# A change to a kernel

A Trainium2 kernel in Tile for eight cores. Each change is traced through the code before it is run; then its result is given, and at the end why.

## The inputs

From the reference program:

~~~python
kernel_name = 'mk_adj_preln_d2_adj_512_122af1'
def setup_float32(seed: int = 0):
    np.random.seed(seed)
    _w = jnp.asarray
    def _rec_inputs():
        import jax
        import jax.numpy as jnp
        _gk = jax.random.key(0)
        x = -0.0002928 + 1 * jax.random.normal(jax.random.fold_in(_gk, 1), (3327, 512), jnp.float32)
        _a = jax.random.bernoulli(jax.random.fold_in(_gk, 2), 0.00480914, (3327, 3327))
        _a = jnp.logical_or(_a, jnp.swapaxes(_a, -1, -2))
        _a = jnp.logical_or(_a, jnp.eye(3327, dtype=bool))
        _af = _a.astype(jnp.float32)
        _af = _af * jax.random.uniform(jax.random.fold_in(_gk, 3), (3327, 3327), jnp.float32, 0.05, 5.41998)
        adj = _af
        return x, adj
    x, adj = _rec_inputs()
    def _L0_gnn_setup():
        import jax, jax.numpy as jnp
        import numpy as np
        N = 8192
        D = 512
        key = jax.random.key(0)
        ks = jax.random.split(key, 6)
        s = 1.0 / np.sqrt(D)
        return {'x': jax.random.normal(ks[0], (N, D), jnp.float32), 'spatial_encoding': jax.random.normal(ks[1], (N, N), jnp.float32), 'edge_encoding': jax.random.normal(ks[2], (N, N), jnp.float32), 'Wq': jax.random.normal(ks[3], (D, D), jnp.float32) * s, 'bq': jnp.zeros((D,), jnp.float32), 'Wk': jax.random.normal(ks[4], (D, D), jnp.float32) * s, 'bk': jnp.zeros((D,), jnp.float32), 'Wv': jax.random.normal(ks[5], (D, D), jnp.float32) * s, 'bv': jnp.zeros((D,), jnp.float32)}
    _L0_gnn_all = _L0_gnn_setup()
    _L0_gnn_in = {k: v for k, v in _L0_gnn_all.items() if k in ('Wq', 'bq', 'Wk', 'bk', 'Wv', 'bv', )}
    del _L0_gnn_all
    def _L1_gnn_setup():
        import jax, jax.numpy as jnp
        import numpy as np
        N = 4096
        D_IN = 512
        D_OUT = 512
        key = jax.random.key(0)
        k1, k2, k3 = jax.random.split(key, 3)
        X = jax.random.normal(k1, (N, D_IN), dtype=jnp.float32)
        A = jax.random.uniform(k2, (N, N), dtype=jnp.float32)
        W = jax.random.normal(k3, (D_OUT, D_IN), dtype=jnp.float32) * (1.0 / np.sqrt(D_IN))
        return {'X': X, 'A': A, 'W': W}
    _L1_gnn_all = _L1_gnn_setup()
    _L1_gnn_in = {k: v for k, v in _L1_gnn_all.items() if k in ('W', )}
    del _L1_gnn_all
    return {
        "x": x,
        "adj": adj,
        "L0_gnn_Wq": _L0_gnn_in["Wq"],
        "L0_gnn_bq": _L0_gnn_in["bq"],
        "L0_gnn_Wk": _L0_gnn_in["Wk"],
        "L0_gnn_bk": _L0_gnn_in["bk"],
        "L0_gnn_Wv": _L0_gnn_in["Wv"],
        "L0_gnn_bv": _L0_gnn_in["bv"],
        "L1_gnn_W": _L1_gnn_in["W"],
    }
def setup_inputs():
    return {k: jnp.asarray(v).astype(jnp.bfloat16) for k, v in setup_float32(0).items()}
~~~

## The kernel

This version passes the check below.

~~~python
import concourse.bass as bass
from concourse import mybir
from concourse.masks import make_identity
BF = mybir.dt.bfloat16
F32 = mybir.dt.float32
AF = mybir.ActivationFunctionType
ALU = mybir.AluOpType
AX = mybir.AxisListType
P = 128
N = 3327
D = 512
KD = 4
NT = 26
MI = 416
EPS = 1e-5
GROUP = [list(range(8))]
ISZ = [128, 128, 128, 32]
IOF = [0, 128, 256, 384]
GA = [(0, 256), (256, 160)]
ZI = [[0, 1], [2, 3]]
def input_shard_spec():
    return {}
def jcol(n):
    if n < 24:
        return 128 * (3 * (n % 8) + n // 8)
    return 3072 if n == 24 else 3199
def kk(n):
    return 127 if n == 24 else 128
def kernel(tc, ins, outs):
    nc = tc.nc
    x, adj = ins["x"], ins["adj"]
    out = outs[0]
    scale = 1.0 / (float(D) ** 0.5)
    with (
        tc.sbuf_pool(name="big", bufs=1) as big,
        tc.sbuf_pool(name="cst", bufs=1) as cst,
        tc.sbuf_pool(name="wrk", bufs=2) as wrk,
        tc.psum_pool(name="ps", bufs=8) as ps,
        tc.manual_schedule(),
    ):
        def psum(shape, dt=F32):
            return ps.tile(shape, dt, tag="ps", name="pst")
        wq = cst.tile([P, KD, D], BF, name="wq", tag="W0")
        nc.sync.dma_start(out=wq[:], in_=ins["L0_gnn_Wq"][:, :].rearrange("(k p) d -> p k d", p=P))
        ident = cst.tile([P, P], BF, name="ident")
        make_identity(nc, ident[:])
        pid = nc.partition_id()
        xo = cst.tile([P, 4, D], BF, name="xo")
        nc.scalar.dma_start(out=xo[:, 0, :], in_=x[bass.ds(pid * 384, 128), :])
        nc.scalar.preload_act_table_set("natural_log_exp_and_others")
        wks = cst.tile([P, KD, 64], BF, name="wks", tag="WK")
        nc.sync.dma_start(out=wks[:], in_=ins["L0_gnn_Wk"][:, bass.ds(pid * 64, 64)].rearrange("(k p) d -> p k d", p=P))
        bq = cst.tile([P, KD], BF, name="bq")
        nc.sync.dma_start(out=bq[:], in_=ins["L0_gnn_bq"][:].rearrange("(k p) -> p k", p=P))
        nc.sync.dma_start(out=xo[:, 1:3, :], in_=x[bass.ds(pid * 384 + 128, 256), :].rearrange("(t p) d -> p t d", p=P))
        nc.sync.dma_start(out=xo[0:16, 3, :], in_=x[bass.ds(pid * 16 + 3072, 16), :])
        nc.sync.dma_start(out=xo[16:32, 3, :], in_=x[bass.ds(pid * 16 + 3199, 16), :])
        an = big.tile([P, 4, N], BF, name="an", tag="B")
        ccs = [(0, 768), (768, 768), (1536, 768), (2304, 1023)]
        def adjload(ci):
            c0, cw = ccs[ci]
            a = nc.sync.dma_start(
                out=an[:, 0:3, c0:c0 + cw],
                in_=adj[bass.ds(pid * 384, 384), c0:c0 + cw].rearrange("(t p) d -> p t d", p=P),
            )
            return a
        def adjload_rem():
            a = nc.sync.dma_start(out=an[0:16, 3, :], in_=adj[bass.ds(pid * 16 + 3072, 16), :])
            nc.sync.dma_start(out=an[16:32, 3, :], in_=adj[bass.ds(pid * 16 + 3199, 16), :])
            return a
        adjload(0)
        ones = cst.tile([P, 1], BF, name="ones")
        nc.vector.memset(ones[:], 1.0)
        onef = cst.tile([P, 1], F32, name="onef")
        nc.vector.memset(onef[:], 1.0)
        epst = cst.tile([P, 1], F32, name="epst")
        nc.vector.memset(epst[:], EPS)
        class LN:
            def __init__(self, src, n, dst):
                self.src, self.n, self.dst = src, n, dst
                self.st = wrk.tile([P, 6], F32, name="st", bufs=4)
                self.mv = wrk.tile([P, 2], F32, name="mv", bufs=4)
                self.rs = wrk.tile([P, 1], F32, name="rs", bufs=4)
                self.nb = wrk.tile([P, 1], F32, name="nb", bufs=4)
            def S(self):
                n = self.n
                nc.vector.bn_stats(out=self.st[:n], in_=self.src)
                nc.vector.bn_aggr(out=self.mv[:n], in_=self.st[:n])
            def R(self):
                n = self.n
                nc.scalar.activation(out=self.rs[:n], in_=self.mv[:n, 1:2], func=AF.Ln, bias=epst[:n])
                nc.scalar.activation(out=self.rs[:n], in_=self.rs[:n], func=AF.Exp, scale=-0.5)
            def N(self):
                n = self.n
                nc.vector.scalar_tensor_tensor(out=self.nb[:n], in0=self.mv[:n, 0:1], scalar=-1.0, in1=self.rs[:n], op0=ALU.mult, op1=ALU.mult)
                nc.scalar.activation(out=self.dst, in_=self.src, func=AF.Relu, scale=self.rs[:n], bias=self.nb[:n])
        ho = cst.tile([P, 4, D], BF, name="ho", tag="HO")
        hto = cst.tile([P, 3, KD, P], BF, name="hto", tag="W3")
        htor = cst.tile([P, KD, 32], BF, name="htor")
        hts = [big.tile([P, 8, D], BF, name=f"ht{s}", tag=f"A{s}") for s in range(3)]
        has = [big.tile([P, 8, D], BF, name=f"ha{s}", tag=f"H{s}") for s in range(3)]
        hr = big.tile([P, 2, D], BF, name="hr", tag="R0")
        at = big.tile([P, NT, MI], BF, name="at")
        gs = cst.tile([P, KD, D], BF, name="gs", tag="GS")
        gown = cst.tile([P, 320], BF, name="gown", tag="GO")
        nc.gpsimd.memset(gown[:], 0.0)
        gall = big.tile([P, 8, 320], BF, name="gall", tag="W1")
        crow = cst.tile([1, D], BF, name="crow")
        cb = cst.tile([P, KD], F32, name="cb")
        qts = [cst.tile([P, KD, w], BF, name=f"qt{g}", tag=f"Q{g}") for g, (_, w) in enumerate(GA)]
        sst = big.tile([P, NT, MI], F32, name="sst", tag="C")
        hrt = big.tile([P, 2, KD, P], BF, name="hrt", tag="R1")
        htcopy = []
        def hT_own(t):
            n = ISZ[t]
            pt = psum([P, KD, P], BF)
            for k in range(KD):
                nc.tensor.transpose(pt[:, k, :n], ho[:n, t, k * P:(k + 1) * P], ident[:n, :n])
            dst = hto[:, t] if t < 3 else htor[:]
            htcopy.append(nc.vector.tensor_copy(out=dst, in_=pt[:, :, :n]))
        def G():
            pg = psum([P, KD, 64])
            for m in range(KD):
                for k in range(KD):
                    nc.tensor.matmul(pg[:, m, :], lhsT=wq[:, k, m * P:(m + 1) * P], rhs=wks[:, k, :], start=(k == 0), stop=(k == KD - 1))
            pc = psum([1, 64])
            for k in range(KD):
                nc.tensor.matmul(pc[:], lhsT=bq[:, k:k + 1], rhs=wks[:, k, :], start=(k == 0), stop=(k == KD - 1))
            return pg, pc
        def gcopy(pg, pc):
            nc.vector.tensor_copy(out=gown[:, 0:256], in_=pg[:].rearrange("p a b -> p (a b)"))
            nc.vector.tensor_copy(out=gown[0:1, 256:320], in_=pc[:])
        def Gin():
            nc.vector.tensor_copy(out=gs[:].rearrange("p k (r f) -> p k r f", r=8), in_=gall[:, :, 0:256].rearrange("p r (k f) -> p k r f", k=KD))
        def Cin():
            nc.vector.tensor_copy(out=crow[:].rearrange("p (r f) -> p r f", r=8), in_=gall[0:1, :, 256:320])
        def cvec():
            pc = psum([P, KD])
            for m in range(KD):
                nc.tensor.matmul(pc[:, m:m + 1], lhsT=crow[:, m * P:(m + 1) * P], rhs=ones[0:1, :], start=True, stop=True)
            nc.vector.tensor_scalar(out=cb[:], in0=pc[:], scalar1=scale, scalar2=None, op0=ALU.mult)
        def qp(g, then=lambda: None):
            for m in range(KD):
                pq = psum([P, GA[g][1]])
                for k in range(KD):
                    w = gs[:, k, m * P:(m + 1) * P]
                    if g == 0:
                        nc.tensor.matmul(pq[:].rearrange("p (t i) -> p t i", t=2), lhsT=w, rhs=hto[:, 0:2, k, :], start=(k == 0), stop=(k == KD - 1))
                    else:
                        nc.tensor.matmul(pq[:, 0:P], lhsT=w, rhs=hto[:, 2, k, :], start=(k == 0), stop=(k == KD - 1))
                if g == 1:
                    for k in range(KD):
                        nc.tensor.matmul(pq[:, P:P + 32], lhsT=gs[:, k, m * P:(m + 1) * P], rhs=htor[:, k, :], start=(k == 0), stop=(k == KD - 1))
                if m == 0:
                    then()
                nc.scalar.activation(out=qts[g][:, m, :], in_=pq[:], func=AF.Identity, scale=scale, bias=cb[:, m:m + 1])
        def adjT(n, eng, defer=False):
            pa = psum([P, 2, 384], BF)
            for u in range(2):
                c0 = jcol(n + u)
                for i in range(3):
                    nc.tensor.transpose(pa[:, u, IOF[i]:IOF[i] + P], an[:, i, c0:c0 + P], ident[:])
            def copy():
                if eng == "a":
                    nc.scalar.copy(out=at[:, n:n + 2, 0:384], in_=pa[:])
                else:
                    nc.vector.tensor_copy(out=at[:, n:n + 2, 0:384], in_=pa[:])
            if defer:
                return copy
            copy()
        def adjT_rem():
            pa = psum([P, NT, 32], BF)
            for n in range(NT):
                c0 = jcol(n)
                nc.tensor.transpose(pa[:, n, :], an[:32, 3, c0:c0 + P], ident[:32, :32])
            nc.vector.tensor_copy(out=at[:, :, 384:416], in_=pa[:])
        def hT(n, k):
            if n < 24:
                return hts[n // 8][:, n % 8, k * P:(k + 1) * P]
            return hrt[:, n - 24, k, :]
        mxs = [cst.tile([P, 2, 256], BF, name="mx0"), cst.tile([P, 3, 160], BF, name="mx1")]
        def scores(g, n0, cnt):
            g0, w = GA[g]
            pS = psum([P, cnt, w])
            for u in range(cnt):
                for k in range(KD):
                    nc.tensor.matmul(pS[:, u, :], lhsT=hT(n0 + u, k), rhs=qts[g][:, k, :], start=(k == 0), stop=(k == KD - 1))
            dst = sst[:, n0:n0 + cnt, g0:g0 + w]
            nc.vector.scalar_tensor_tensor(out=dst, in0=at[:, n0:n0 + cnt, g0:g0 + w], scalar=2.0, in1=pS[:], op0=ALU.mult, op1=ALU.add)
            cp = nc.scalar.copy
            if n0 == 0:
                cp(out=mxs[g][:], in_=dst)
            else:
                sb = wrk.tile([P, cnt, w], BF, name="sb", tag="sb", bufs=3)
                cp(out=sb[:], in_=dst)
                flush_max(g)
                pend[g].append((cnt, sb))
        pend = [[], []]
        def flush_max(g):
            while pend[g]:
                cnt, sb = pend[g].pop()
                nc.vector.tensor_tensor(out=mxs[g][:, :cnt], in0=mxs[g][:, :cnt], in1=sb[:], op=ALU.max)
        mcs = cst.tile([P, 4], BF, name="mcs")
        mb = cst.tile([P, 1, MI], F32, name="mb", tag="MB")
        mbs = [mb[:, :, g0:g0 + w] for g0, w in GA]
        def max_f(g):
            flush_max(g)
            m = mxs[g]
            nc.vector.tensor_tensor(out=m[:, 0, :], in0=m[:, 0, :], in1=m[:, 1, :], op=ALU.max)
            if g == 1:
                nc.vector.tensor_tensor(out=m[:, 0, :], in0=m[:, 0, :], in1=m[:, 2, :], op=ALU.max)
        def max_t(g):
            w = GA[g][1]
            m = mxs[g]
            pm = psum([P, 2, P], BF)
            for q, i in enumerate(ZI[g]):
                z = ISZ[i]
                nc.tensor.transpose(pm[:z, q, :], m[:, 0, q * P:q * P + z], ident[:])
            if g == 0:
                nc.vector.reduce_max(out=mcs[:, 0:2], in_=pm[:], axis=AX.X)
            else:
                nc.vector.reduce_max(out=mcs[:, 2:3], in_=pm[:, 0, :], axis=AX.X)
                nc.vector.reduce_max(out=mcs[:32, 3:4], in_=pm[:32, 1, :], axis=AX.X)
        def max_b(g):
            pb = psum([P, GA[g][1]])
            for q, i in enumerate(ZI[g]):
                z = ISZ[i]
                nc.tensor.matmul(pb[:, q * P:q * P + z], lhsT=mcs[:z, i:i + 1].to_broadcast([z, P]), rhs=ident[:z, :z], start=True, stop=True)
            nc.scalar.copy(out=mbs[g][:, 0, :], in_=pb[:])
        pT = big.tile([P, NT, MI], BF, name="pT", tag="B")
        def expo(g, n0, cnt, eng=nc.vector):
            g0, w = GA[g]
            dd = wrk.tile([P, 2, 256], F32, name="dd", tag="dd", bufs=4)
            dv = dd[:].rearrange("p a b -> p (a b)")[:, :cnt * w].rearrange("p (a b) -> p a b", a=cnt)
            eng.tensor_tensor(out=dv, in0=sst[:, n0:n0 + cnt, g0:g0 + w], in1=mbs[g].to_broadcast([P, cnt, w]), op=ALU.subtract)
            nc.scalar.activation(out=pT[:, n0:n0 + cnt, g0:g0 + w], in_=dv, func=AF.Exp)
        SUB = [nc.vector, nc.gpsimd]
        GB = [(n, min(3, NT - n)) for n in range(0, NT, 3)]
        with tc.collective(replica_groups=GROUP, sems=8, shared_outs=[gall[:]] + [h[:] for h in hts] + [h[:] for h in has] + [hr[:]]) as cc:
            pw = psum([P, P])
            def warm(c):
                for _ in range(c):
                    nc.tensor.matmul(pw[:], lhsT=ident[:], rhs=ident[:], start=True, stop=True)
            warm(32)
            cc_inc = {}
            def send_hT(t):
                cc_inc["t", t] = cc.remote_dma_broadcast_einops(hts[t][:], hto[:, t].rearrange("p k i -> p (k i)"), remote_sem=cc.sems[t], repeat="R p f -> S p R f")
            L = [LN(xo[:ISZ[t], t, :], ISZ[t], ho[:ISZ[t], t, :]) for t in range(4)]
            L[0].S()
            L[0].R()
            L[0].N()
            gcopy(*G())
            gi = cc.remote_dma_broadcast_einops(gall[:], gown[:], remote_sem=cc.sems[7], repeat="R p f -> S p R f")
            L[1].S()
            L[1].R()
            warm(8)
            hT_own(0)
            send_hT(0)
            def after(i, *dmas):
                for d in dmas:
                    tc.add_manual_dep(d.ins, i.ins.name, mybir.DependencyInfo(mybir.DependencyClass.Sync, mybir.DependencyReason.DATA), reason="behind a send")
            after(htcopy[0], adjload(1), adjload(2), adjload(3))
            L[1].N()
            L[2].S()
            L[2].R()
            L[2].N()
            warm(16)
            hT_own(1)
            send_hT(1)
            cc.wait_inc(cc.sems[7], gi, acquire=[gall[:]])
            Gin()
            c0 = adjT(0, "v", True)
            adjT(8, "a")
            c16 = adjT(16, "v", True)
            hT_own(2)
            send_hT(2)
            Cin()
            c0()
            c16()
            after(htcopy[2], adjload_rem())
            qp(0, cvec)
            L[3].S()
            L[3].R()
            L[3].N()
            cc.wait_inc(cc.sems[0], cc_inc["t", 0], acquire=[hts[0][:]])
            scores(0, 0, 2)
            for s in range(3):
                adjT(8 * s + 2, "va"[s % 2])
            hT_own(3)
            ra = cc.remote_dma_broadcast_einops(hr[:, 0, :], ho[0:16, 3, :], remote_sem=cc.sems[6], repeat="R p f -> S (R p) f")
            rb = cc.remote_dma_broadcast_einops(hr[:, 1, :], ho[16:32, 3, :], remote_sem=cc.sems[6], repeat="R p f -> S (R p) f")
            hi = [cc.remote_dma_broadcast_einops(has[s][:], ho[:, s, :], remote_sem=cc.sems[3 + s], repeat="R p f -> S p R f") for s in range(3)]
            for s in range(1, 3):
                cc.wait_inc(cc.sems[s], cc_inc["t", s], acquire=[hts[s][:]])
            cc.wait_inc(cc.sems[6], ra + rb, acquire=[hr[:]])
            for s in range(3):
                cc.wait_inc(cc.sems[3 + s], hi[s], acquire=[has[s][:]])
        for s in range(3):
            adjT(8 * s + 4, "va"[s % 2])
        scores(0, 2, 2)
        qp(1)
        for s in range(3):
            adjT(8 * s + 6, "va"[s % 2])
        scores(0, 4, 2)
        adjT(24, "a")
        for n in range(6, 24, 2):
            if n == 20:
                for u in range(2):
                    pt = psum([P, KD, P], BF)
                    for k in range(KD):
                        nc.tensor.transpose(pt[:, k, :], hr[:, u, k * P:(k + 1) * P], ident[:])
                    nc.vector.tensor_copy(out=hrt[:, u], in_=pt[:])
            scores(0, n, 2)
        scores(0, 24, 2)
        adjT_rem()
        wown = cst.tile([P, D], BF, name="wown", tag="U1")
        nc.sync.dma_start(out=wown[0:64, :], in_=ins["L0_gnn_Wv"][bass.ds(pid * 64, 64), :])
        nc.sync.dma_start(out=wown[64:128, :], in_=ins["L1_gnn_W"][bass.ds(pid * 64, 64), :])
        wto = cst.tile([P, D], BF, name="wto", tag="U0")
        wta = cst.tile([P, 8, D], BF, name="wta", tag="GS")
        bv = cst.tile([P, D], BF, name="bv")
        nc.sync.dma_start(out=bv[:], in_=ins["L0_gnn_bv"][:].partition_broadcast(P))
        dg = cst.tile([P, 4, P], BF, name="dg")
        nc.gpsimd.memset(dg[:], 0.0)
        for t in range(3):
            nc.sync.dma_start(out=dg[:, t, :], in_=adj[bass.ds(pid * 384 + 128 * t, 128), bass.ds(pid * 384 + 128 * t, 128)])
        nc.sync.dma_start(out=dg[0:16, 3, 0:16], in_=adj[bass.ds(pid * 16 + 3072, 16), bass.ds(pid * 16 + 3072, 16)])
        nc.sync.dma_start(out=dg[16:32, 3, 16:32], in_=adj[bass.ds(pid * 16 + 3199, 16), bass.ds(pid * 16 + 3199, 16)])
        def wtrans():
            pw = psum([P, KD, P], BF)
            for k in range(KD):
                nc.tensor.transpose(pw[:, k, :], wown[:, k * P:(k + 1) * P], ident[:])
            nc.scalar.copy(out=wto[:], in_=pw[:].rearrange("p a b -> p (a b)"))
        def wT(which, k):
            return wta[:, :, k * P + which * 64:k * P + which * 64 + 64]
        for q, (n, c) in enumerate(GB):
            if q == 7:
                wtrans()
            scores(1, n, c)
            if q == 1:
                max_f(0)
            if q == 2:
                max_t(0)
            if q == 3:
                max_b(0)
            if q >= 4:
                expo(0, 2 * (q - 4), 2, SUB[q % 2])
        xb = cst.tile([P, 4, D], F32, name="xb")
        x1 = xb
        h1o = cst.tile([P, 4, D], BF, name="h1o", tag="W1")
        rz = cst.tile([P, 4], F32, name="rz")
        h1s = [big.tile([P, 8, D], BF, name=f"h1{s}", tag=f"A{s}") for s in range(3)]
        h1r = big.tile([P, 2, D], BF, name="h1r", tag="R1")
        uts = [cst.tile([P, KD, w], BF, name=f"ut{g}", tag=f"U{g}") for g, (_, w) in enumerate(GA)]
        def rowtile(main, rem, n):
            if n < 24:
                return main[n // 8][:, n % 8, :]
            return rem[:, n - 24, :]
        def prod(acc, main, rem, rhs, g, n, last):
            g0, w = GA[g]
            k_ = kk(n)
            r = rowtile(main, rem, n)
            for d in range(KD):
                nc.tensor.matmul(acc[d][:], lhsT=r[:k_, d * P:(d + 1) * P], rhs=rhs[:k_, n, g0:g0 + w], start=(n == 0), stop=last and n == NT - 1)
        def evac(acc, dst):
            for d in range(KD):
                if d % 2:
                    nc.vector.tensor_copy(out=dst[:, d, :], in_=acc[d][:])
                else:
                    nc.scalar.copy(out=dst[:, d, :], in_=acc[d][:])
        zs = cst.tile([P, MI], F32, name="zs", tag="MB")
        def zred(i):
            o, z = IOF[i], ISZ[i]
            nc.vector.reduce_sum(out=zs[:, o:o + z], in_=pT[:, 0:24, o:o + z].rearrange("p n i -> p i n"), axis=AX.X)
        def zsum(g):
            pz = psum([P, 2])
            for q, i in enumerate(ZI[g]):
                z = ISZ[i]
                nc.tensor.matmul(pz[:z, q:q + 1], lhsT=zs[:, IOF[i]:IOF[i] + z], rhs=onef[:], start=True, stop=False)
                for n in (24, 25):
                    k_ = kk(n)
                    nc.tensor.matmul(pz[:z, q:q + 1], lhsT=pT[:k_, n, IOF[i]:IOF[i] + z], rhs=ones[:k_], start=False, stop=(n == 25))
            for q, i in enumerate(ZI[g]):
                z = ISZ[i]
                nc.vector.reciprocal(out=rz[:z, i:i + 1], in_=pz[:z, q:q + 1])
        def outproj(g, i):
            z = ISZ[i]
            o = IOF[i] - GA[g][0]
            po = psum([P, D])
            for d in range(KD):
                nc.tensor.matmul(po[:z], lhsT=uts[g][:, d, o:o + z], rhs=wT(0, d), start=(d == 0), stop=(d == KD - 1))
            nc.vector.scalar_tensor_tensor(out=x1[:z, i, :], in0=po[:z], scalar=rz[:z, i:i + 1], in1=xb[:z, i, :], op0=ALU.mult, op1=ALU.add)
            l = LN(x1[:z, i, :], z, h1o[:z, i, :])
            l.S()
            l.R()
            return l
        with tc.collective(replica_groups=GROUP, sems=5, shared_outs=[wta[:]] + [h[:] for h in h1s] + [h1r[:]]) as cc:
            def send(dst, src, t):
                return cc.remote_dma_broadcast_einops(dst, src, remote_sem=cc.sems[t], repeat="R p f -> S p R f")
            def sendr(dst, src):
                a = cc.remote_dma_broadcast_einops(dst[:, 0, :], src[0:16, 3, :], remote_sem=cc.sems[3], repeat="R p f -> S (R p) f")
                b = cc.remote_dma_broadcast_einops(dst[:, 1, :], src[16:32, 3, :], remote_sem=cc.sems[3], repeat="R p f -> S (R p) f")
                return a + b
            acc = [psum([P, 256]) for _ in range(KD)]
            wi = send(wta[:], wto[:], 4)
            cc.wait_inc(cc.sems[4], wi, acquire=[wta[:]])
            jobs = [lambda n=n: expo(0, n, 2, SUB[n // 2 % 2]) for n in range(10, NT, 2)]
            for q, (n, c) in enumerate(GB):
                jobs.append(lambda n=n, c=c, q=q: expo(1, n, c, SUB[q % 3 == 2]))
            for n in range(NT):
                if n == 1:
                    max_f(1)
                if n == 5:
                    max_t(1)
                if n == 8:
                    max_b(1)
                if jobs and (n % 2 == 0 or n > 12):
                    jobs.pop(0)()
                prod(acc, has, hr, pT, 0, n, True)
            for j in jobs:
                j()
            zred(0)
            evac(acc, uts[0])
            zred(1)
            zred(2)
            zred(3)
            for i in range(4):
                z = ISZ[i]
                nc.gpsimd.tensor_tensor(out=xb[:z, i, :], in0=xo[:z, i, :], in1=bv[:z], op=ALU.add)
            acc = [psum([P, 160]) for _ in range(KD)]
            for n in range(NT):
                if n == 6:
                    zsum(0)
                if n == 8:
                    l0 = outproj(0, 0)
                    l1 = outproj(0, 1)
                    l0.N()
                    e0 = send(h1s[0][:], h1o[:, 0, :], 0)
                    l1.N()
                    e1 = send(h1s[1][:], h1o[:, 1, :], 1)
                prod(acc, has, hr, pT, 1, n, True)
            evac(acc, uts[1])
            zsum(1)
            l2 = outproj(1, 2)
            l3 = outproj(1, 3)
            l2.N()
            e2 = send(h1s[2][:], h1o[:, 2, :], 2)
            l3.N()
            e3 = sendr(h1r, h1o)
            for s, e in enumerate((e0, e1, e2)):
                cc.wait_inc(cc.sems[s], e, acquire=[h1s[s][:]])
            cc.wait_inc(cc.sems[3], e3, acquire=[h1r[:]])
        dj = cst.tile([P, 4], F32, name="dj")
        dm = wrk.tile([P, 4, P], F32, name="dm", tag="dd", bufs=4)
        nc.vector.tensor_tensor(out=dm[:], in0=dg[:], in1=ident[:].unsqueeze(1).to_broadcast([P, 4, P]), op=ALU.mult)
        nc.vector.reduce_sum(out=dj[:], in_=dm[:], axis=AX.X)
        dsc = cst.tile([P, 4], F32, name="dsc")
        nc.scalar.activation(out=dsc[:], in_=dj[:], func=AF.Ln, bias=1.0)
        nc.scalar.activation(out=dsc[:], in_=dsc[:], func=AF.Exp, scale=-0.5)
        zts = [cst.tile([P, KD, w], BF, name=f"zt{g}", tag=f"Q{g}") for g, (_, w) in enumerate(GA)]
        tpo = cst.tile([P, 4, D], BF, name="tpo", tag="W0")
        tpa = big.tile([P, 3, 8, D], BF, name="tpa", tag="C")
        tps = [tpa[:, s] for s in range(3)]
        tpr = big.tile([P, 2, D], BF, name="tpr", tag="R0")
        def own(acc, g):
            for q, i in enumerate(ZI[g]):
                for d in range(KD):
                    z = ISZ[i]
                    o = IOF[i] - GA[g][0]
                    nc.tensor.matmul(acc[d][:, o:o + z], lhsT=h1o[:z, i, d * P:(d + 1) * P], rhs=ident[:z, :z], start=False, stop=(q == 1))
        def temp(g, i):
            z = ISZ[i]
            o = IOF[i] - GA[g][0]
            po = psum([P, D])
            for d in range(KD):
                nc.tensor.matmul(po[:z], lhsT=zts[g][:, d, o:o + z], rhs=wT(1, d), start=(d == 0), stop=(d == KD - 1))
            nc.scalar.activation(out=tpo[:z, i, :], in_=po[:z], func=AF.Copy, scale=dsc[:z, i:i + 1])
        oo = cst.tile([P, 4, D], BF, name="oo", tag="HO")
        identf = cst.tile([P, P], F32, name="identf", tag="GO")
        make_identity(nc, identf[:])
        def finish(i, src, c0=0, cw=D):
            z = ISZ[i]
            rl = wrk.tile([P, D], F32, name="rl", tag="dd", bufs=4)
            nc.scalar.activation(out=rl[:z, :cw], in_=src, func=AF.Relu, scale=dsc[:z, i:i + 1])
            nc.vector.tensor_tensor(out=oo[:z, i, c0:c0 + cw], in0=rl[:z, :cw], in1=x1[:z, i, c0:c0 + cw], op=ALU.add)
        def second(acc, i, n, c0=0, cw=D):
            k_ = kk(n)
            nc.tensor.matmul(acc[:], lhsT=at[:k_, n, IOF[i]:IOF[i] + P], rhs=rowtile(tps, tpr, n)[:k_, c0:c0 + cw], start=(n == 0), stop=False)
        def second_own(acc, i, c0=0, cw=D):
            nc.tensor.matmul(acc[:], lhsT=ident[:], rhs=tpo[:, i, c0:c0 + cw], start=False, stop=True)
        with tc.collective(replica_groups=GROUP, sems=4, shared_outs=[tpa[:], tpr[:]]) as cc:
            acc = [psum([P, 256]) for _ in range(KD)]
            for n in range(NT):
                prod(acc, h1s, h1r, at, 0, n, False)
            own(acc, 0)
            evac(acc, zts[0])
            acc = [psum([P, 160]) for _ in range(KD)]
            for n in range(NT):
                if n == 4:
                    temp(0, 0)
                    e0 = send(tps[0], tpo[:, 0, :], 0)
                    temp(0, 1)
                    e1 = send(tps[1], tpo[:, 1, :], 1)
                prod(acc, h1s, h1r, at, 1, n, False)
            own(acc, 1)
            evac(acc, zts[1])
            cc.wait_inc(cc.sems[0], e0, acquire=[tps[0]])
            a0 = psum([P, D])
            for n in range(8):
                second(a0, 0, n)
            temp(1, 2)
            e2 = send(tps[2], tpo[:, 2, :], 2)
            temp(1, 3)
            e3 = sendr(tpr, tpo)
            cc.wait_inc(cc.sems[1], e1, acquire=[tps[1]])
            cc.wait_inc(cc.sems[2], e2, acquire=[tps[2]])
            cc.wait_inc(cc.sems[3], e3, acquire=[tpr[:]])
        oa = [big.tile([P, 8, D], BF, name=f"oa{s}", tag=f"H{s}") for s in range(2)]
        ob = [big.tile([P, 8, 256], BF, name=f"ob{s}", tag=f"A{s}") for s in range(2)]
        orr = big.tile([P, 2, D], BF, name="orr", tag="R1")
        ov = out[0:3072, :].rearrange("(r t p) d -> t p r d", t=3, p=P)
        with tc.collective(replica_groups=GROUP, sems=5, shared_outs=[o[:] for o in oa] + [o[:] for o in ob] + [orr[:]]) as cc:
            a1 = psum([P, D])
            for n in range(8, 16):
                second(a0, 0, n)
            for n in range(16):
                second(a1, 1, n)
            for n in range(16, NT):
                second(a0, 0, n)
            second_own(a0, 0)
            finish(0, a0[:])
            f0 = send(oa[0][:], oo[:, 0, :], 0)
            for n in range(16, NT):
                second(a1, 1, n)
            second_own(a1, 1)
            finish(1, a1[:])
            f1 = send(oa[1][:], oo[:, 1, :], 1)
            pr = psum([P, KD, 32])
            for d in range(KD):
                for n in range(NT):
                    k_ = kk(n)
                    nc.tensor.matmul(pr[:, d, :], lhsT=rowtile(tps, tpr, n)[:k_, d * P:(d + 1) * P], rhs=at[:k_, n, 384:416], start=(n == 0), stop=False)
                nc.tensor.matmul(pr[:, d, :], lhsT=tpo[:32, 3, d * P:(d + 1) * P], rhs=ident[:32, :32], start=False, stop=True)
            rT = cst.tile([P, KD, 32], F32, name="rT", tag="WK")
            nc.vector.tensor_copy(out=rT[:], in_=pr[:])
            c0 = psum([P, 256])
            for n in range(NT):
                second(c0, 2, n, 0, 256)
                if n == 8:
                    pq = psum([P, D])
                    for d in range(KD):
                        nc.tensor.transpose(pq[:32, d * P:(d + 1) * P], rT[:, d, :], identf[:])
                    finish(3, pq[:32])
                    f3 = sendr(orr, oo)
            second_own(c0, 2, 0, 256)
            finish(2, c0[:], 0, 256)
            f2 = send(ob[0][:], oo[:, 2, 0:256], 2)
            c1 = psum([P, 256])
            for n in range(NT):
                second(c1, 2, n, 256, 256)
            second_own(c1, 2, 256, 256)
            finish(2, c1[:], 256, 256)
            f4 = send(ob[1][:], oo[:, 2, 256:512], 4)
            cc.wait_inc(cc.sems[0], f0, acquire=[oa[0][:]])
            cc.wait_inc(cc.sems[1], f1, acquire=[oa[1][:]])
            cc.wait_inc(cc.sems[3], f3, acquire=[orr[:]])
            cc.wait_inc(cc.sems[2], f2, acquire=[ob[0][:]])
            cc.wait_inc(cc.sems[4], f4, acquire=[ob[1][:]])
            nc.sync.dma_start(out=ov[0], in_=oa[0][:])
            nc.sync.dma_start(out=ov[1], in_=oa[1][:])
            nc.sync.dma_start(out=out[3072:3200, :], in_=orr[:, 0, :])
            nc.sync.dma_start(out=out[3200:3327, :], in_=orr[1:128, 1, :])
            nc.sync.dma_start(out=ov[2][:, :, 0:256], in_=ob[0][:])
            nc.sync.dma_start(out=ov[2][:, :, 256:512], in_=ob[1][:])
~~~

## The check

Each version is built for the chip and then run in the instruction-level simulator with its race detector on. The run must end, and the outputs must be finite and agree with the reference within bounds. A version can fail by a data race, a semaphore race, a deadlock, NaN or inf, wrong values, a read of memory that it has not written, or a refusal by the build. The simulator fills memory that was never written with NaN and refuses most reads of bytes that still belong to an earlier tile. Tile gives a tile its slot at its first write; tiles of one tag take their slots in the order in which the code first writes them, while other ready work may be reordered; a deadlock over slots is found when the kernel is built.

## Change 1, to the kernel above

~~~diff
--- before.py
+++ after.py
@@ -339,12 +339,12 @@
             scores(1, n, c)
             if q == 1:
                 max_f(0)
-            if q == 2:
+            if q == 3:
                 max_t(0)
-            if q == 3:
+            if q == 4:
                 max_b(0)
-            if q >= 4:
-                expo(0, 2 * (q - 4), 2, SUB[q % 2])
+            if q >= 5:
+                expo(0, 2 * (q - 5), 2, SUB[(q + 1) % 2])
         xb = cst.tile([P, 4, D], F32, name="xb")
         x1 = xb
         h1o = cst.tile([P, 4, D], BF, name="h1o", tag="W1")
@@ -404,24 +404,26 @@
             acc = [psum([P, 256]) for _ in range(KD)]
             wi = send(wta[:], wto[:], 4)
             cc.wait_inc(cc.sems[4], wi, acquire=[wta[:]])
-            jobs = [lambda n=n: expo(0, n, 2, SUB[n // 2 % 2]) for n in range(10, NT, 2)]
+            jobs = [lambda n=n: expo(0, n, 2, SUB[n // 2 % 2]) for n in range(8, NT, 2)]
             for q, (n, c) in enumerate(GB):
                 jobs.append(lambda n=n, c=c, q=q: expo(1, n, c, SUB[q % 3 == 2]))
+                if q in (1, 3):
+                    jobs.append(lambda q=q: zred(q // 2))
             for n in range(NT):
                 if n == 1:
                     max_f(1)
-                if n == 5:
+                if n == 7:
                     max_t(1)
-                if n == 8:
+                if n == 10:
                     max_b(1)
                 if jobs and (n % 2 == 0 or n > 12):
                     jobs.pop(0)()
                 prod(acc, has, hr, pT, 0, n, True)
+            while len(jobs) > 5:
+                jobs.pop(0)()
+            evac(acc, uts[0])
             for j in jobs:
                 j()
-            zred(0)
-            evac(acc, uts[0])
-            zred(1)
             zred(2)
             zred(3)
             for i in range(4):
~~~

### Trace

1. The diff, hunk by hunk.
 - Score loop: `max_t(0)` moves from q == 2 to q == 3, and `max_b(0)` from 3 to 4. The first `expo(0, ...)` moves from q == 4 to q == 5, with engine index `(q + 1) % 2`. Touches `mxs[0]`, `mcs`, `mb` (tag "MB"), `dd`, `sst`, `pT` and one PSUM slot each for `pm` and `pb`.
 - Job list: the group 0 range starts at 8. `zred(0)` and `zred(1)` become jobs after the second and fourth `expo(1, ...)`. Touches `zs` (tag "MB") and `pT`.
 - Product loop: `max_t(1)` goes to n == 7 and `max_b(1)` to n == 10.
 - Tail: a `while len(jobs) > 5` drain, then `evac`, then the leftover jobs, then `zred(2)` and `zred(3)`.

2. Score loop by hand. `GB` has nine entries, n = 0, 3, ..., 24, the last with count 2.
 - q = 1 runs `max_f(0)`, q = 3 `max_t(0)`, q = 4 `max_b(0)`.
 - q = 5, 6, 7, 8 run `expo(0, 0)`, `expo(0, 2)`, `expo(0, 4)`, `expo(0, 6)`, on vector, gpsimd, vector, gpsimd.
 - The first read of `mbs[0]` is at q = 5. It is written at q = 4 by `nc.scalar.copy(out=mbs[g][:, 0, :], in_=pb[:])`.
 - `mcs[:, 0:2]` is written by `max_t(0)` before `max_b(0)` reads it.
 The order within group 0 is kept.

3. Are the operands legal on gpsimd? `expo` reads `sst` and `mb` and writes `dd`, all SBUF tiles. The Trainium skill's PSUM page bars GpSimd from PSUM, and no PSUM operand appears. Legal.

4. Does `prod` for group 0 ever read an unwritten `pT` column? Before the loop, tiles 0 to 7 are issued. Pops happen when `n % 2 == 0 or n > 12`.
 - n = 0 pops `expo(0, 8)`, n = 2 pops 10, n = 4 pops 12, n = 6 pops 14, n = 8 pops 16, n = 10 pops 18, n = 12 pops 20, n = 13 pops 22, n = 14 pops 24.
 - `prod` n = 8 needs the job from n = 0. `prod` n = 14 needs the one from n = 6, n = 20 the one from n = 12, and n = 24 the one from n = 14.
 Each pop stands before its `prod`, so every write is coded ahead of its read.

5. How many jobs remain after the loop? The list holds 9 group 0 jobs, 9 group 1 jobs and 2 `zred` jobs, 20 in all. Pops number 7 (n = 0, 2, ..., 12) plus 13 (n = 13 to 25), also 20. The list is empty at the end, so the `while` and the `for` after `evac` do nothing.

6. The last eleven pops, in order:
 - n = 15 `expo(1, 0)`, n = 16 `expo(1, 3)`, n = 17 `zred(0)`.
 - n = 18 `expo(1, 6)`, n = 19 `expo(1, 9)`, n = 20 `zred(1)`.
 - n = 21 to 25: `expo(1, 12)`, `expo(1, 15)`, `expo(1, 18)`, `expo(1, 21)`, `expo(1, 24)`.
 The lambda binds `q=q`, and `q // 2` gives 0 for q = 1 and 1 for q = 3, so the indices are right.

7. Does `zred(0)` read all its data written? It reads `pT[:, 0:24, 0:128]`. All group 0 `expo` calls are issued by n = 14, before n = 17. `zred(1)` reads columns 128 to 256, also complete. The data side closes there.

8. Is `mbs[1]` ready for `expo(1, 0)`? `max_f(1)` is at n = 1, `max_t(1)` at n = 7, `max_b(1)` at n = 10, and the first group 1 `expo` is at n = 15. The order holds. `max_b(1)` writes columns 256 to 416 of `mb` while group 0 `expo` calls keep reading columns 0 to 256, a disjoint range.

9. Where does `zred` write? `nc.vector.reduce_sum(out=zs[:, o:o + z], ...)`, and `zs = cst.tile([P, MI], F32, name="zs", tag="MB")`. The other holder of that tag is `mb = cst.tile([P, 1, MI], F32, name="mb", tag="MB")`. The pool is `tc.sbuf_pool(name="cst", bufs=1)`, so the two tiles share one slot of 416 × 4 = 1664 bytes per partition. Neither declaration is in the diff.

10. When does `mb` give up that slot? A tile is released after all its accessors. The readers of `mb` are the `expo` calls, through `in1=mbs[g].to_broadcast([P, cnt, w])`. Its last reader is now `expo(1, 24)` at n = 25. The first write of `zs` is `zred(0)` at n = 17. Seven `expo(1, ...)` calls, n0 = 6 to 24, still read `mb` after that point in the code.

11. Before the change, all 17 jobs were popped inside the loop and `zred(0)` stood after `for j in jobs`, so every reader of `mb` preceded the first write of `zs`. The change breaks exactly that order.

12. Can those later readers run while `zred(0)` waits for the slot? Their engine is `SUB[q % 3 == 2]`: q = 2, 5, 8 run on gpsimd, and q = 3, 4, 6, 7 run on vector. `zred(0)` is a vector instruction, and the kernel opens `tc.manual_schedule()`, under which the written order is taken as the order on the engine. The Trainium skill's TensorE page calls the VectorE queue strict FIFO. So `expo(1, 9)`, `expo(1, 12)`, `expo(1, 18)` and `expo(1, 21)` sit behind `zred(0)`, and `zred(0)` needs the slot that only their completion frees. That is a cycle.

13. Could reordering save it? The remaining group 1 calls need only `sst`, `mb`, a `dd` slot and `pT` columns 256 and up, none produced by `zred(0)`. A free scheduler could move them ahead and break the cycle. The printed `tc.manual_schedule()` and the hand-interleaved jobs speak against that freedom, but its implementation is not among the printed lines.

14. Remaining places. `evac(acc, uts[0])` follows the last `prod`, which has stop at n = 25. `uts[0]` shares "U0" with `wto`, whose send was waited on through `cc.sems[4]`. PSUM: four `acc` tiles plus one temporary for `pm` or `pb` fit in eight slots. No semaphore count changes. `zsum(0)` comes after all four `zred` calls.

15. Weighing. Data order, indices, PSUM slots and semaphores hold. The one fault is the "MB" slot: the first write of `zs` is placed before the last readers of `mb` in the same vector order. Because the slot is withheld until release, the wait shows as a slot deadlock at build rather than as overwritten maxima. The forecast is a deadlock, with some doubt left for a scheduler that lifts the later `expo` calls over `zred(0)`.

Verdict before the run: it deadlocks (chance of passing: 7 in 100).

### Result

The version deadlocked.

~~~text
concourse.bass_interp.DeadlockException: Deadlock detected!
Tile zs_915 (needed by I-1037, InstTensorReduce from kernel.py::374) is waiting for a slot of tag 'MB' of pool 'cst' (bufs=1); all of that tag's slots are held by mb_164.
If the tiles on a line above must be live at the same time, raise bufs= for their tag or give some of them another tag.
Core 0, ins I-1050, InstTensorTensor from kernel.py::235 deadlocked waiting for instruction I-1037, InstTensorReduce from kernel.py::374 to start in instruction I-1050
Core 0, ins I-1051, InstActivation from kernel.py::236 deadlocked waiting for instruction I-1050, InstTensorTensor from kernel.py::235 to complete in instruction I-1051
Core 0, ins I-1056, InstTensorReduce from kernel.py::374 deadlocked waiting for instruction I-1050, InstTensorTensor from kernel.py::235 to start in instruction I-1056
Core 0, ins I-1062, InstTensorTensor from kernel.py::235 deadlocked waiting for instruction I-1050, InstTensorTensor from kernel.py::235 to start in instruction I-1062
Core 0, ins I-1062, InstTensorTensor from kernel.py::235 deadlocked waiting for instruction I-1056, InstTensorReduce from kernel.py::374 to start in instruction I-1062
Core 0, ins I-1063, InstActivation from kernel.py::236 deadlocked waiting for instruction I-1062, InstTensorTensor from kernel.py::235 to complete in instruction I-1063
Core 0, ins I-1063, InstActivation from kernel.py::236 deadlocked waiting for instruction I-1051, InstActivation from kernel.py::236 to start in instruction I-1063
Core 0, ins I-1069, InstTensorTensor from kernel.py::235 deadlocked waiting for instruction I-1062, InstTensorTensor from kernel.py::235 to start in instruction I-1069
Core 0, ins I-1070, InstActivation from kernels/tile_own_ebe7c
~~~

## Trying a fix

Steps 9 to 12 found it: `zs_915` (I-1037, `zred(0)`) waits for slot 'MB', held by `mb_164`, while I-1050, a later `expo` subtraction, waits for I-1037. `zs` needs another slot; "W3" holds only `hto`, last read before this phase, so the early `zred` jobs stay.

~~~diff
--- before.py
+++ after.py
@@ -369,5 +369,5 @@
                 else:
                     nc.scalar.copy(out=dst[:, d, :], in_=acc[d][:])
-        zs = cst.tile([P, MI], F32, name="zs", tag="MB")
+        zs = cst.tile([P, MI], F32, name="zs", tag="W3")
         def zred(i):
             o, z = IOF[i], ISZ[i]
~~~

`hto` takes 3 × 4 × 128 × 2 = 3072 bytes per partition and `zs` 1664, so the pool does not grow. The readers of `hto` are `send_hT` and `qp`, all coded before the score loop of group 1, and none depends on `zred(0)`. The cycle is gone. The remaining doubt is the release of `hto` after its broadcasts and a fault hidden in the later pops of `dd`; both look sound. Chance of passing: 93 in 100.

The patched version passed the check.

The run confirms that moving `zs` off "MB" ends the deadlock at build and that no second fault was hidden, in the `dd` pops or in the reuse of `hto`'s slot; the patched version was not run on a chip. The patch cures the fault and keeps the early `zred` jobs. It gives up no part of the change: `zs` now waits for `hto`'s release. A tag of its own would cost 1664 more bytes per partition.

## Why change 1 failed

The deciding rule is one slot per tag, held until the accessors of its holder have finished. It comes from `bufs=1` in the code and from the message. The reduce waits for the slot, and a reader that must finish before the slot is free waits behind the reduce. Before the change the same shared tag was safe, because `zred(0)` followed `for j in jobs`, after every `expo`.

On a chip. The build stops while the instructions are being ordered, so no program exists and nothing reaches a chip.

The trace in hindsight. The forecast before the run was right. Steps 9 to 12 decided it, and the counts in steps 5, 6 and 10 recount correctly.

Step 14 is false in "whose send was waited on through `cc.sems[4]`": `cc.wait_inc` executes nothing here and acquires only `wta`, so it does not guard the reuse of `wto` by `uts[0]`. That did not touch the outcome.

Step 12's reading of `tc.manual_schedule()` as keeping the written order rested on unprinted implementation, and step 13 left the doubt open. The message settles it for this vector queue: a later `expo` waits for the reduce to start. The patched version, with only the tag of `zs` changed, passed.

To carry over. When the first write of a tile is moved earlier, list every access to the tile whose slot it must take. The build deadlocks if any of those accesses waits for that write, whether by standing behind it in its engine's order or through a chain of other waits.
